# A change to a kernel

A Trainium2 kernel in raw Bass. Each change is traced through the code before it is run; then its result is given, and at the end why.

## The inputs

From the reference program:

~~~python
kernel_name = 'mk_decoder_preln_d1_seqx_r8_a07ee6'
~~~

The reference program's inputs, by name, type and shape:

~~~text
x: float32 [16, 128, 128]
ctx_1024: float32 [16, 128, 128]
fside_BxSxS2_0: float32 [16, 128, 128]
mask_BxS2_ik0: int32 [16, 128]
L0_attn_w_qkvb: float32 [3088, 128]
L0_attn_w_o: float32 [128, 1024]
L0_attn_ln_g: float32 [128]
L0_attn_ln_b: float32 [128]
L0_xattn_WQ_w: float32 [128, 128]
L0_xattn_WQ_b: float32 [128]
L0_xattn_WK_w: float32 [128, 128]
L0_xattn_WK_b: float32 [128]
L0_xattn_WV_w: float32 [128, 128]
L0_xattn_WV_b: float32 [128]
L0_xattn_WO_w: float32 [128, 128]
L0_xattn_WO_b: float32 [128]
L0_ffn_w_gate: float32 [512, 128]
L0_ffn_w_up: float32 [512, 128]
L0_ffn_w_down: float32 [128, 512]
~~~

## The kernel

This version passes the check below. Parts that the changes do not touch are left out, as marked.

~~~python
from contextlib import ExitStack
import concourse.bass as bass
import numpy as np
from concourse import mybir
ALU = mybir.AluOpType
ACT = mybir.ActivationFunctionType
AX_X = mybir.AxisListType.X
F32 = mybir.dt.float32
BF16 = mybir.dt.bfloat16
I32 = mybir.dt.int32
P = 128
T = 16
NB = 128
D = 128
H = 16
DH = 64
HC = 4
NC = H // HC
NP = HC // 2
# ... lines 20 to 25 left out
BT = B4 * T
KBW = B4 * 2 * T1
# ... lines 28 to 33 left out
FF = 512
LN_EPS = 1e-5
# ... lines 36 to 38 left out
ROUND = 12582912.0
def psum_uses():
    uses = [("xT", g) for g in range(4)] + [("beta",)]
    for c in range(NC + 1):
        if c < NC:
            uses += [("qk", c, n, p, a) for n in range(4) for p in range(NP) for a in range(2)]
        else:
            uses += [("xk", n) for n in range(4)]
        if c >= 1:
# ... lines 48 to 60 stand in the diff
def decoder_layer(nc, x, ctxT, fside, mask, maskT, wk, wq, wv, wbeta, wo, ln_g, ln_b,
                  xwq, xwk, xwv, xwo, xbq, xbk, xbv, xbo, wgate, wup, wdown, ident, sel, tri, out):
    USE = psum_uses()
    with ExitStack() as stack:
        def sb(name, shape, dt=F32):
            return stack.enter_context(nc.sbuf_tensor(name, shape, dt))
        def ps(name, shape):
            return stack.enter_context(nc.psum_tensor(name, shape, F32))
        def sem(name):
            return stack.enter_context(nc.semaphore(name))
        gram_dram = nc.dram_tensor("gram_scratch", (NC, 2, NB, T, RUN), F32, kind="Internal").ap()
        mem_dram = nc.dram_tensor("mem_scratch", (NC, NB, T, HC * T), F32, kind="Internal").ap()
        xs = sb("xs", [P, T, D])
        xn = sb("xn", [P, T, D])
# ... lines 75 to 82 left out
        xwq_s = sb("xwq_s", [P, D])
        xwk_s = sb("xwk_s", [P, D])
        xwv_s = sb("xwv_s", [P, D])
        xwo_s = sb("xwo_s", [P, D])
# ... lines 87 to 93 stand in the diff
        ones = sb("ones", [P, P])
        half = sb("half", [P, 4])
        stats = sb("stats", [P, T, 6])
        mv = sb("mv", [P, T, 2])
        rstd = sb("rstd", [P, T])
# ... lines 99 to 102 left out
        Kb = ra_[:, 0:8192].rearrange("p (t j k) -> p t j k", t=T, j=4)
        bias_s = ra_[:, 8192:10240].rearrange("p (t k) -> p t k", t=T)
        mrow = sb("mrow", [P, T, P])[:, :, :]
        ex = sb("ex", [P, 2, 512])
        rl = sb("rl", [P, 2, 512])
# ... lines 108 to 111 left out
        am = sb("am", [P, T, HC, T])
        tmp = sb("tmp", [P, 4 * 64])
        small = sb("small", [P, 8, T, HC])
        V = sb("V", [P, NG, HC * DH])
        mb = sb("mb", [P, NG, B8, HC * T])
        ot = sb("ot", [P, NP, T, NB])
        mb_flat = mb[:, :, :, :].rearrange("p a b c -> p (a b c)")
        QP = [ot[:, 0, :, :], ot[:, 1, :, :]] + [
            mb_flat[:, 2048 * k:2048 * k + 2048].rearrange("p (t q) -> p t q", t=T) for k in (1, 2)]
        pt = mb_flat[:, 0:2048].rearrange("p (j n) -> p j n", j=4)
        vp = V[:, :, :].rearrange("p a b -> p (a b)").rearrange("p (u h f) -> p u h f", u=2, h=H)
        tt = arena[:, 0:2 * H * P].rearrange("p (a h k) -> p a h k", a=2, h=H)
        pen = tt[:, 1, :, :]
        mx = sb("mx", [P, 2, H])
        rs = sb("rs", [P, 2, H])
        rden = sb("rden", [P, 2, H])
# ... lines 128 to 151 stand in the diff
        wqk_in = sem("wqk_in")
        w_in = sem("w_in")
        id_in = sem("id_in")
        c_in = sem("c_in")
        xw_in = sem("xw_in")
# ... lines 157 to 162 stand in the diff
        pool_step = sem("pool_step")
        ones_set = sem("ones_set")
        xn_ready = sem("xn_ready")
        var_ready = sem("var_ready")
        var_eps = sem("var_eps")
        rstd_ready = sem("rstd_ready")
# ... lines 169 to 179 left out
        apply_full = sem("apply_full")
# ... lines 181 to 185 left out
        s_full = sem("s_full")
        s_max = sem("s_max")
        t_exp = sem("t_exp")
        pt_full = sem("pt_full")
        pt_ev = [sem("pt_ev0"), sem("pt_ev1")]
        p_norm = sem("p_norm")
        rden_ready = sem("rden_ready")
# ... lines 193 to 207 stand in the diff
                    .rearrange("p q (b h s) -> p q b h s", b=B4, h=2)[:, :, :, e, :])
        def gram_copy(m, p, piece):
            q0, nq = PIECES[piece]
            g = 3 * (NP * m + p) + piece
            return (DG[:, m % 2, q0:q0 + nq, :, 2 * p:2 * p + 2, :].rearrange("p q b h s -> p (q b) (h s)"),
                    pg[:, g % 4, 0:nq * KBW].rearrange("p (r w) -> p r w", w=2 * T1))
        def drained(eng, use):
            eng.wait_ge(pj_free[USE[use] % 2], USE[use] // 2 + 1)
        def filled(eng, use):
            eng.wait_ge(pj_full, USE[use] + 1)
        block = stack.enter_context(nc.Block())
        @block.sync
        def _(sp):
            x_v = x.rearrange("t b d -> b t d")
            for g in range(4):
                sp.dma_start(xs[:, 4 * g:4 * g + 4, :], x_v[:, 4 * g:4 * g + 4, :]).then_inc(x_in[g], 16)
            sp.dma_start(id_s[:, :], ident).then_inc(id_in, 16)
# ... lines 225 to 230 stand in the diff
                         row_broadcast(tri, 2 * T * T)).then_inc(c_in, 16)
            for n, r in enumerate((ln_g, ln_b, xbv, xbo)):
                sp.dma_start(rows[:, n, :], row_broadcast(r, D)).then_inc(c_in, 16)
            sp.dma_start(cols[:, 0:1], xbq).then_inc(c_in, 16)
            sp.dma_start(cols[:, 1:2], xbk).then_inc(c_in, 16)
            sp.dma_start(sel_s[:, :], sel).then_inc(c_in, 16)
# ... lines 237 to 252 left out
            for c in range(NC):
# ... lines 254 to 272 left out
                if c == NC - 1:
                    filled(sp, ("qk", NC - 1, 3, NP - 1, 1))
                    sp.dma_start(ctx_s, ctxT).then_inc(ctx_in, 16)
                    sp.dma_start(bias_s, fside.rearrange("t q k -> q t k")).then_inc(bias_in, 16)
# ... lines 277 to 290 stand in the diff
        def _(pe):
            def take(use):
                n = USE[use]
                if n >= 2:
                    pe.wait_ge(pj_free[n % 2], n // 2)
                return bank(use)
# ... lines 297 to 356 left out
            def project_out(c):
                pe.wait_ge(apply_ev, 4 * NP * (c + 1))
                for g in range(4):
                    o = take(("wo", c, g))
                    for j in range(4):
                        for p in range(NP):
                            mm = nc.tensor.matmul(o[:, 128 * j:128 * j + 128], ot[:, p, 4 * g + j, :],
                                                  wo_s[:, NP * c + p, :], start=(p == 0), stop=(p == NP - 1))
                    mm.then_inc(pj_full, 1)
            for c in range(NC + 1):
                if c < NC:
                    units = [(n, p) for n in range(4) for p in range(NP)]
                    project_qk(c, *units[0])
                    for u, unit in enumerate(units):
# ... lines 371 to 376 stand in the diff
                    for n in range(4):
                        nc.tensor.matmul(take(("xk", n)), xwk_s[:, :], ctx_s[:, 512 * n:512 * n + 512],
                                         start=True, stop=True).then_inc(pj_full, 1)
# ... lines 380 to 383 left out
            for n in range(4):
# ... lines 385 to 389 left out
                mm.then_inc(pj_full, 1)
            for g in range(4):
                turn_rows("x1T", 1, g)
            for g in range(4):
                drained(pe, ("x1T", g))
                nc.tensor.matmul(take(("xq", g)), xwq_s[:, :], xT[:, 512 * g:512 * g + 512],
# ... lines 396 to 489 stand in the diff
                ins.then_inc(pj_free[USE[use] % 2], 1)
            for g in range(4):
                filled(act, ("xT", g))
                freed(nc.scalar.activation(
# ... lines 494 to 548 left out
            def place_queries(g):
                drained(act, ("xq", g))
                for j in range(2):
                    nc.scalar.activation(QP[j][:, 4 * g:4 * g + 4, :].rearrange("p t q -> p (t q)"), ex[:, g % 2, :],
# ... lines 553 to 626 stand in the diff
                v = xs[:, 4 * g:4 * g + 4, :]
                nc.gpsimd.tensor_tensor(v, v, rows[:, 1, :].unsqueeze(1).broadcast_to([P, 4, D]),
                                        ALU.add).then_inc(xs_biased, 1)
# ... lines 630 to 652 left out
            for ins in ((pen, mrow, mcol[:, :].unsqueeze(2).broadcast_to([P, T, P]), ALU.mult),
                        (bias_s, bias_s, pen, ALU.mult)):
                nc.gpsimd.tensor_tensor(ins[0], ins[1], ins[2], ins[3]).then_inc(pool_step, 1)
                steps += 1
                pool.wait_ge(pool_step, steps)
            nc.gpsimd.tensor_scalar(pen, pen, -1.0, -NEG, ALU.add, ALU.mult).then_inc(pool_step, 1)
            pool.wait_ge(pool_step, steps + 1)
# ... lines 660 to 668 stand in the diff
            for g in range(4):
                pool.wait_ge(xn_ready, 4 + g + 1)
# ... lines 671 to 684 stand in the diff
            norms = [0]
            def link(ins):
# ... lines 687 to 692 stand in the diff
                link(last)
                for t in range(4 * g, 4 * g + 4):
                    last = nc.vector.bn_aggr(mv[:, t, :], stats[:, t, :])
                last.then_inc(var_ready, 1)
                norms[0] += 1
                return norms[0]
            def normalise(dst, src, g, norm):
                dve.wait_ge(rstd_ready, norm)
                for t in range(4 * g, 4 * g + 4):
                    last = nc.vector.tensor_scalar(dst[:, t, :], src[:, t, :], mv[:, t, 0:1], rstd[:, t:t + 1],
                                                   ALU.subtract, ALU.mult)
                return last
            norm_of = []
            for g in range(5):
                if g < 4:
                    dve.wait_ge(x_in[g], 16)
                    norm_of.append(row_stats(xs, g))
# ... lines 710 to 716 stand in the diff
            link(nc.vector.tensor_scalar(beta[:, :, :], beta[:, :, :], 1.0, None, ALU.add))
            link(nc.vector.reciprocal(beta[:, :, :], beta[:, :, :]))
            def positive_features(c, n, p):
                u = NP * (4 * c + n) + p
# ... lines 721 to 744 left out
            def solve_start(c):
                dve.wait_ge(gh_in, 32 * (c + 1))
                if c >= 1:
                    dve.wait_ge(mt_sent, 16 * c)
                Hh, G = gh[:, 0, :, :, 0:T], gh[:, 1, :, :, 0:T]
                qsum, ksum = gh[:, 0, :, :, T], gh[:, 1, :, :, T]
                be = beta[:, :, HC * c:HC * c + HC]
                sht = "p s h t -> p t h s"
                def tri_of(k):
                    return tri_s[:, k, :, :].unsqueeze(2).broadcast_to(full)
                link(nc.vector.reciprocal(ra, ksum))
                link(nc.vector.tensor_tensor(am[:, :, :, :], tri_of(0), over_t(ra), ALU.mult))
                link(nc.vector.tensor_tensor(gm[:, :, :, :], G, am[:, :, :, :], ALU.mult))
                link(nc.vector.tensor_tensor(am[:, :, :, :], tri_of(1), over_t(ra), ALU.mult))
                link(nc.vector.tensor_tensor(yt[:, :, :, :].rearrange(sht), Hh, am[:, :, :, :], ALU.mult))
                nc.vector.tensor_reduce(kd, gm[:, :, :, :], AX_X, ALU.add)
                link(nc.vector.tensor_reduce(gam, yt[:, :, :, :].rearrange(sht), AX_X, ALU.add))
                if c >= 1:
                    add_projected(c - 1, 0)
                    add_projected(c - 1, 1)
                link(nc.vector.tensor_tensor(kd, kd, ra, ALU.mult))
                link(nc.vector.memset(kd[:, 0, :], 1.0))
                link(nc.vector.tensor_scalar(den, kd, MEM_EPS, None, ALU.add))
                nc.vector.reciprocal(u, den)
                link(nc.vector.scalar_tensor_tensor(out=gam, in0=qsum, scalar=MEM_EPS, in1=gam,
                                                    op0=ALU.mult, op1=ALU.add))
                link(nc.vector.reciprocal(gam, gam))
                nc.vector.tensor_scalar(gam, gam, MEM_SCALE, None, ALU.mult)
                link(nc.vector.tensor_tensor(r1, be, kd, ALU.mult))
                link(nc.vector.tensor_tensor(wm, r1, u, ALU.mult))
                link(nc.vector.tensor_tensor(rho, wm, u, ALU.mult))
                link(nc.vector.tensor_tensor(rho, rho, ra, ALU.mult))
                link(nc.vector.tensor_tensor(gm[:, :, :, :], gm[:, :, :, :],
                                             rho.unsqueeze(3).broadcast_to(full), ALU.mult))
# ... lines 779 to 791 left out
            def copy_values(c):
                for n in range(8):
                    use = ("v", c, n)
                    filled(dve, use)
                    nc.vector.tensor_copy(V[:, 2 * n:2 * n + 2, :].rearrange("p a b -> p (a b)"),
                                          bank(use)).then_inc(pj_free[USE[use] % 2], 1)
            def add_projected(c, g):
                use = ("wo", c, g)
# ... lines 800 to 820 stand in the diff
            solve_end(NC - 1)
            dve.wait_ge(bias_in, 32)
            nc.vector.tensor_scalar(mrow, mrow.bitcast(I32), 0.0, None, ALU.not_equal).then_inc(mask_ready, 1)
            copy_values(NC - 1)
            def attention_stats(g):
                drained(dve, ("wo", NC - 1, g))
# ... lines 827 to 870 left out
            for g in range(4):
# ... lines 872 to 881 left out
                for j in (2, 3):
                    last = nc.vector.tensor_scalar(
                        QP[j][:, 4 * g:4 * g + 4, :].rearrange("p t q -> p (t q)"), ex[:, g % 2, :],
                        sel_s[:, 4 + j:5 + j], None, ALU.mult)
                    last.then_inc(qp_ready[1], 1)
            dve.wait_ge(bias_ready, 1)
# ... lines 888 to 1000 stand in the diff
    a = {n: np.asarray(v) for n, v in inputs.items()}
    w = a["L0_attn_w_qkvb"].reshape(H, 3 * DH + 1, D)
# ... lines 1003 to 1039 left out
    for name, v in host.items():
        v = np.ascontiguousarray(v)
        arrays[f"in_{name}"] = v
        args.append(nc.dram_tensor(f"in_{name}", v.shape, mybir.dt.from_np(v.dtype), kind="ExternalInput").ap())
    args.append(nc.dram_tensor("out_0", (T, NB, D), F32, kind="ExternalOutput").ap())
# ... lines 1045 to 1047 left out
~~~

## The check

Each version is built for the chip and then run in the instruction-level simulator with its race detector on. The run must end, and the outputs must be finite and agree with the reference within bounds. A version can fail by a data race, a semaphore race, a deadlock, NaN or inf, wrong values, a read of memory that it has not written, or a refusal by the build. The simulator fills memory that was never written with NaN and refuses most reads of bytes that still belong to an earlier tile.

## Change 1, to the kernel above

~~~diff
--- before.py
+++ after.py
@@ -48,13 +48,6 @@
             uses += [("v", c - 1, n) for n in range(8)] + [("wo", c - 1, n) for n in range(4)]
     uses += [("xv", n) for n in range(4)]
     uses += [("x1T", g) for g in range(4)] + [("xq", g) for g in range(4)]
-    for i in range(T + 2):
-        if i >= 2:
-            uses.append(("xo", i - 2))
-        if 1 <= i <= T:
-            uses.append(("pv", i - 1))
-    uses += [("x2T", g) for g in range(4)]
-    uses += [("down", t) for t in range(T)]
     return {u: n for n, u in enumerate(uses)}
 def row_broadcast(dram, n):
     return bass.AP(tensor=dram.tensor, offset=0, ap=[[0, P], [1, n]])
@@ -87,7 +80,6 @@
         rows = sb("rows", [P, 4, D])
         cols = sb("cols", [P, 2])
         id_s = sb("id_s", [P, P])
-        id_b = sb("id_b", [P, P], BF16)
         sel_s = sb("sel_s", [P, 8])
         selb = sb("selb", [P, 4])
         tri_s = sb("tri_s", [P, 2, T, T])
@@ -128,24 +120,27 @@
         o2T = sb("o2T", [P, 2, D])
         mcol_i = sb("mcol_i", [P, T], I32)
         mcol = sb("mcol", [P, T])
-        wgu_f = mb_flat[:, 6144:6144 + 2 * FF].rearrange("p (a n) -> p a n", a=2)
-        wd_f = mb_flat[:, 7168:7168 + FF].rearrange("p (a n) -> p a n", a=4)
+        ot_flat = ot[:, :, :, :].rearrange("p a t b -> p (a t b)")
+        wgu_f = ot_flat[:, 0:2 * FF].rearrange("p (a n) -> p a n", a=2)
+        wd_f = ot_flat[:, 2 * FF:3 * FF].rearrange("p (a n) -> p a n", a=4)
         wgu_b = sb("wgu_b", [P, 2, FF], BF16)
         wd_b = sb("wd_b", [P, 4, D], BF16)
         wsum = sb("wsum", [P, 3])
         wmean = sb("wmean", [P, 3])
         wsc = sb("wsc", [P, 3])
-        fq = sb("fq", [P, 6, T])
-        xqb = sb("xqb", [P, 4, D], BF16)
-        xqT = ex[:, :, :].rearrange("p a n -> p (a n)").bitcast(BF16).rearrange("p (t k) -> p t k", t=T)
-        hs = tt[:, 0, :, :].rearrange("p h k -> p (h k)").rearrange("p (a n) -> p a n", n=FF)
-        gs = tt[:, 1, :, :].rearrange("p h k -> p (h k)").rearrange("p (a n) -> p a n", n=FF)
-        hq = rl[:, 0, :].bitcast(BF16).rearrange("p (a n) -> p a n", a=2)
-        hT = rl[:, 1, :].bitcast(BF16).rearrange("p (a n) -> p a n", a=2)
+        wgu2 = sb("wgu2", [P, 1])
+        fq = sb("fq", [P, 4, T])
         hqs = sb("hqs", [P, 2, 4])
+        th = ex
+        hh = rl
+        am_b = am[:, :, :, :].rearrange("p s h t -> p (s h t)").bitcast(BF16)
+        hT = am_b[:, 0:2 * FF].rearrange("p (a n) -> p a n", a=2)
+        xqT = am_b[:, 2 * FF:2 * FF + 2 * P].rearrange("p (a n) -> p a n", a=2)
         pj = ps("pj", [P, 2, 512])
         pg = ps("pg", [P, 4, 512])
         pa = ps("pa", [P, 2, 512])
+        p_pv = pj[:, 0, 0:D]
+        p_xo, p_xT, p_dn = (pj[:, 1, D * k:D * k + D] for k in range(3))
         def bank(use):
             return pj[:, USE[use] % 2, :]
         x_in = [sem(f"x_in{g}") for g in range(4)]
@@ -157,6 +152,7 @@
         ctx_in = sem("ctx_in")
         fw_in = sem("fw_in")
         bias_in = sem("bias_in")
+        wmean_full = sem("wmean_full")
         pj_full = sem("pj_full")
         pj_free = [sem("pj_free0"), sem("pj_free1")]
         dve_step = sem("dve_step")
@@ -193,15 +189,22 @@
         qp_ready = [sem("qp_ready0"), sem("qp_ready1")]
         vp_zero = sem("vp_zero")
         vp_ready = sem("vp_ready")
-        wq_ready = sem("wq_ready")
         wsum_ready = sem("wsum_ready")
-        fx_ready = sem("fx_ready")
+        o2T_ready = sem("o2T_ready")
+        pv_full = sem("pv_full")
+        xo_full = sem("xo_full")
+        xo_added = sem("xo_added")
+        xq_ready = sem("xq_ready")
+        xT_full = sem("xT_full")
+        xT_ready = sem("xT_ready")
         gu_full = sem("gu_full")
-        silu_ready = sem("silu_ready")
         gu_free = sem("gu_free")
+        tanh_ready = sem("tanh_ready")
         hq_ready = sem("hq_ready")
         hT_full = sem("hT_full")
         hT_ready = sem("hT_ready")
+        dn_full = sem("dn_full")
+        dn_added = sem("dn_added")
         out_sent = sem("out_sent")
         def keys_apart(e, slot, q):
             return (KQ[64 * e:64 * e + 64, slot, q, 2 * BT:KQW]
@@ -225,6 +228,9 @@
             sp.dma_start(wb_s[:, :], wbeta).then_inc(wqk_in, 16)
             sp.dma_start(wqk_s[:, :, 0, :], wq).then_inc(wqk_in, 16)
             sp.dma_start(wqk_s[:, :, 1, :], wk).then_inc(wqk_in, 16)
+            sp.dma_start(wgu_f[:, 0, :], wgate).then_inc(fw_in, 16)
+            sp.dma_start(wgu_f[:, 1, :], wup).then_inc(fw_in, 16)
+            sp.dma_start(wd_f[:, :, :], wdown).then_inc(fw_in, 16)
             sp.dma_start(wv_s[:, :], wv).then_inc(w_in, 16)
             sp.dma_start(wo_s[:, :, :], wo).then_inc(w_in, 16)
             sp.dma_start(tri_s[:, :, :, :].rearrange("p a t s -> p (a t s)"),
@@ -277,14 +283,9 @@
                     sp.dma_start(mrow.rearrange("p t k -> p (t k)").bitcast(I32),
                                  row_broadcast(mask, T * NB)).then_inc(bias_in, 16)
             send_matrices(NC - 1)
-            sp.wait_ge(apply_full, 4 * NP * NC)
-            sp.dma_start(wgu_f[:, 0, :], wgate).then_inc(fw_in, 16)
-            sp.dma_start(wgu_f[:, 1, :], wup).then_inc(fw_in, 16)
-            sp.dma_start(wd_f[:, :, :], wdown).then_inc(fw_in, 16)
             out_v = out.rearrange("t b d -> b t d")
             for g in range(4):
-                for t in range(4 * g, 4 * g + 4):
-                    drained(sp, ("down", t))
+                sp.wait_ge(dn_added, 4 * g + 4)
                 sp.dma_start(out_v[:, 4 * g:4 * g + 4, :], xs[:, 4 * g:4 * g + 4, :]).then_inc(out_sent, 16)
             sp.wait_ge(out_sent, 64)
         @block.tensor
@@ -371,6 +372,11 @@
                         if u + 1 < len(units):
                             project_qk(c, *units[u + 1])
                         grams(c, *unit)
+                    if c == 0:
+                        pe.wait_ge(wsum_ready, 1)
+                        pe.wait_ge(ones_set, 2)
+                        nc.tensor.matmul(pa[:, 0, 0:3], ones[:, :], wsum[:, :],
+                                         start=True, stop=True).then_inc(wmean_full, 1)
                 else:
                     pe.wait_ge(ctx_in, 16)
                     pe.wait_ge(xw_in, 64)
@@ -396,94 +402,89 @@
                                  start=True, stop=True).then_inc(pj_full, 1)
             for n in range(4):
                 drained(pe, ("xk", n))
-            for i in range(T + 2):
+            for g in range(4):
+                drained(pe, ("xq", g))
+            for i in range(T + 5):
+                t, tx, tg, td = i - 1, i - 2, i - 3, i - 4
+                here, before = i < T, 1 <= i <= T
                 def scores(j):
-                    if i >= 1:
-                        pe.wait_ge(t_exp, 4 * (i - 1) + j + 1)
-                    nc.tensor.matmul(pg[:, j, :], QP[j][:, i, :], Kb[:, i, :, :],
+                    n = 4 * i + j
+                    if n >= 2:
+                        pe.wait_ge(t_exp, n - 1)
+                    nc.tensor.matmul(pg[:, j % 2, :], QP[j][:, i, :], Kb[:, i, :, :],
                                      start=True, stop=True).then_inc(s_full, 1)
                 def turn_probs(j):
-                    n = 4 * (i - 1) + j
-                    pe.wait_ge(p_norm, n + 1)
-                    if n >= 2:
-                        pe.wait_ge(pt_ev[j % 2], n // 2)
+                    pe.wait_ge(p_norm, 4 * t + j + 1)
+                    if t >= 1 or j >= 2:
+                        pe.wait_ge(pt_ev[j % 2], 2 * t + j // 2)
                     for h in range(4):
                         mm = nc.tensor.transpose(pa[:, j % 2, 128 * h:128 * h + 128],
-                                                 tt[:, (i - 1) % 2, 4 * j + h, :], id_s[:, :])
+                                                 tt[:, t % 2, 4 * j + h, :], id_s[:, :])
                     mm.then_inc(pt_full, 1)
                 def weigh_values(j):
-                    t = i - 1
-                    o = take(("pv", t)) if j == 0 else bank(("pv", t))
-                    pe.wait_ge(pt_ev[j % 2], (4 * t + j) // 2 + 1)
+                    pe.wait_ge(pt_ev[j % 2], 2 * t + j // 2 + 1)
                     for h in range(4 * j, 4 * j + 4):
-                        mm = nc.tensor.matmul(o[:, 0:128], vp[:, t % 2, h, :], pt[:, j, 128 * (h % 4):128 * (h % 4) + 128],
+                        mm = nc.tensor.matmul(p_pv, vp[:, t % 2, h, :], pt[:, j, 128 * (h % 4):128 * (h % 4) + 128],
                                               start=(h == 0), stop=(h == H - 1))
                     return mm
-                here, before = i < T, 1 <= i <= T
                 if here:
                     if i % 4 == 0:
                         for e in range(2):
                             pe.wait_ge(qp_ready[e], 2 * (i // 4 + 1))
                     scores(0)
                     scores(1)
-                if i >= 2:
-                    t = i - 2
-                    o = take(("xo", t))
-                    drained(pe, ("pv", t))
-                    nc.tensor.matmul(o[:, 0:128], o2T[:, t % 2, :], xwo_s[:, :],
-                                     start=True, stop=True).then_inc(pj_full, 1)
+                if 1 <= td <= T:
+                    pe.wait_ge(dn_added, td)
+                if 0 <= tg < T:
+                    pe.wait_ge(xq_ready, tg + 1)
+                    if tg >= 1:
+                        pe.wait_ge(xo_added, tx)
+                    nc.tensor.transpose(p_xT, xn[:, tg, :], id_s[:, :]).then_inc(xT_full, 1)
+                if 0 <= tx < T:
+                    pe.wait_ge(o2T_ready, tx + 1)
+                    if tx >= 1:
+                        pe.wait_ge(xo_added, tx)
+                    nc.tensor.matmul(p_xo, o2T[:, tx % 2, :], xwo_s[:, :], start=True, stop=True).then_inc(xo_full, 1)
                 if before:
                     turn_probs(0)
                     turn_probs(1)
+                if 0 <= tg < T:
+                    pe.wait_ge(xT_ready, tg + 1)
+                    if tg >= 1:
+                        pe.wait_ge(gu_free, tg)
+                    for k in range(2):
+                        mm = nc.tensor.matmul(pg[:, 2 + k, :], xqT[:, tg % 2, :], wgu_b[:, k, :],
+                                              start=True, stop=True)
+                    mm.then_inc(gu_full, 1)
                 if here:
                     scores(2)
                     scores(3)
                 if before:
-                    pe.wait_ge(vp_ready, i)
+                    if t >= 1:
+                        pe.wait_ge(o2T_ready, t)
+                    pe.wait_ge(vp_ready, t + 1)
                     weigh_values(0)
                     turn_probs(2)
                     weigh_values(1)
                     turn_probs(3)
                     weigh_values(2)
-                    weigh_values(3).then_inc(pj_full, 1)
-            pe.wait_ge(wsum_ready, 1)
-            pe.wait_ge(ones_set, 2)
-            nc.tensor.matmul(pg[:, 3, 0:3], ones[:, :], wsum[:, :], start=True, stop=True).then_inc(s_full, 1)
-            pe.wait_ge(wq_ready, 1)
-            for g in range(4):
-                pe.wait_ge(fx_ready, g + 1)
-                o = take(("x2T", g))[:, 0:256].bitcast(BF16)
-                for j in range(4):
-                    mm = nc.tensor.transpose(o[:, 128 * j:128 * j + 128], xqb[:, j, :], id_b[:, :])
-                mm.then_inc(pj_full, 1)
-            for i in range(T + 2):
-                if i < T:
-                    if i % 4 == 0:
-                        drained(pe, ("x2T", i // 4))
-                    if i >= 2:
-                        pe.wait_ge(gu_free, i - 1)
-                    for k in range(2):
-                        mm = nc.tensor.matmul(pg[:, 2 * (i % 2) + k, :], xqT[:, i, :], wgu_b[:, k, :],
-                                              start=True, stop=True)
-                    mm.then_inc(gu_full, 1)
-                if 1 <= i <= T:
-                    t = i - 1
-                    pe.wait_ge(hq_ready, t + 1)
-                    if t >= 2:
-                        pe.wait_ge(hT_ready, t - 1)
-                    o = pa[:, t % 2, 0:256].bitcast(BF16)
+                if 0 <= td < T:
+                    pe.wait_ge(hq_ready, td + 1)
+                    pe.wait_ge(pt_ev[0], 2 * min(t + 1, T))
                     for k in range(4):
-                        mm = nc.tensor.transpose(o[:, 128 * k:128 * k + 128],
-                                                 hq[:, t % 2, 128 * k:128 * k + 128], id_b[:, :])
+                        mm = nc.tensor.transpose(pa[:, 0, 128 * k:128 * k + 128],
+                                                 hh[:, td % 2, 128 * k:128 * k + 128], id_s[:, :])
                     mm.then_inc(hT_full, 1)
-                if i >= 2:
-                    t = i - 2
-                    pe.wait_ge(hT_ready, t + 1)
-                    o = take(("down", t))
+                if before:
+                    weigh_values(3).then_inc(pv_full, 1)
+                if 0 <= td < T:
+                    pe.wait_ge(hT_ready, td + 1)
+                    pe.wait_ge(xT_ready, min(tg + 1, T))
+                    pe.wait_ge(xo_added, min(tx + 1, T))
                     for k in range(4):
-                        mm = nc.tensor.matmul(o[:, 0:128], hT[:, t % 2, 128 * k:128 * k + 128], wd_b[:, k, :],
+                        mm = nc.tensor.matmul(p_dn, hT[:, td % 2, 128 * k:128 * k + 128], wd_b[:, k, :],
                                               start=(k == 0), stop=(k == 3))
-                    mm.then_inc(pj_full, 1)
+                    mm.then_inc(dn_full, 1)
         @block.scalar
         def _(act):
             def freed(ins, use):
@@ -553,74 +554,73 @@
                                          ACT.Copy, scale=sel_s[:, 4 + j:5 + j]).then_inc(qp_ready[0], 1)
             for g in range(4):
                 place_queries(g)
-            for i in range(T + 2):
+            for i in range(T + 5):
+                t, tg, td = i - 1, i - 3, i - 4
+                here, before = i < T, 1 <= i <= T
                 def exps(j):
                     act.wait_ge(s_max, 4 * i + j + 1)
                     if i >= 2:
                         act.wait_ge(pt_full, 4 * (i - 2) + j + 1)
                     for h in range(4 * j, 4 * j + 4):
                         last = nc.scalar.activation(
-                            tt[:, i % 2, h, :], pg[:, j, 128 * (h % 4):128 * (h % 4) + 128], ACT.Exp,
+                            tt[:, i % 2, h, :], pg[:, j % 2, 128 * (h % 4):128 * (h % 4) + 128], ACT.Exp,
                             bias=mx[:, i % 2, h:h + 1], scale=-1.0, accum_out=rs[:, i % 2, h:h + 1])
                     last.then_inc(t_exp, 1)
                 def copy_probs(j):
-                    t = i - 1
                     act.wait_ge(pt_full, 4 * t + j + 1)
                     if t >= 1:
-                        filled(act, ("pv", t - 1))
+                        act.wait_ge(pv_full, t)
                     nc.scalar.activation(pt[:, j, :], pa[:, 0, :], ACT.Copy).then_inc(pt_ev[0], 1)
-                here, before = i < T, 1 <= i <= T
+                if 0 <= tg < T:
+                    act.wait_ge(xT_full, tg + 1)
+                    if tg + 1 < T:
+                        act.wait_ge(xo_full, tg + 2)
+                    if tg >= 2:
+                        act.wait_ge(gu_full, tg - 1)
+                    nc.scalar.activation(xqT[:, tg % 2, :], p_xT, ACT.Copy, bias=-ROUND).then_inc(xT_ready, 1)
                 if here:
                     exps(0)
-                    exps(1)
                 if before:
                     copy_probs(0)
+                if here:
+                    exps(1)
+                if 0 <= tg < T:
+                    act.wait_ge(gu_full, tg + 1)
+                    if tg >= 2:
+                        act.wait_ge(gu_free, tg - 1)
+                    nc.scalar.activation(th[:, tg % 2, :], pg[:, 2, :], ACT.Tanh,
+                                         scale=fq[:, 2, tg:tg + 1]).then_inc(tanh_ready, 1)
                 if here:
                     exps(2)
                 if before:
                     copy_probs(2)
                 if here:
                     exps(3)
+                if 0 <= td < T:
+                    act.wait_ge(hT_full, td + 1)
+                    if td >= 2:
+                        act.wait_ge(dn_full, td - 1)
+                    nc.scalar.activation(hT[:, td % 2, :], pa[:, 0, :], ACT.Copy, bias=-ROUND).then_inc(hT_ready, 1)
                 if before:
-                    t = i - 1
-                    filled(act, ("pv", t))
+                    act.wait_ge(pv_full, t + 1)
                     if t >= 2:
-                        filled(act, ("xo", t - 2))
-                    freed(nc.scalar.activation(o2T[:, t % 2, :], bank(("pv", t))[:, 0:128], ACT.Copy), ("pv", t))
-            for g in range(4):
-                filled(act, ("x2T", g))
-                freed(nc.scalar.activation(xqT[:, 4 * g:4 * g + 4, :].rearrange("p t k -> p (t k)"),
-                                           bank(("x2T", g))[:, 0:256].bitcast(BF16), ACT.Copy), ("x2T", g))
-            for i in range(T + 1):
-                if i < T:
-                    act.wait_ge(gu_full, i + 1)
-                    if i >= 2:
-                        act.wait_ge(gu_free, i - 1)
-                    nc.scalar.activation(gs[:, i % 2, :], pg[:, 2 * (i % 2), :], ACT.Silu,
-                                         scale=fq[:, 2, i:i + 1]).then_inc(silu_ready, 1)
-                if i >= 1:
-                    t = i - 1
-                    act.wait_ge(hT_full, t + 1)
-                    if t >= 2:
-                        filled(act, ("down", t - 2))
-                    nc.scalar.activation(hT[:, t % 2, :], pa[:, t % 2, 0:256].bitcast(BF16),
-                                         ACT.Copy).then_inc(hT_ready, 1)
+                        act.wait_ge(xo_full, t - 1)
+                    nc.scalar.activation(o2T[:, t % 2, :], p_pv, ACT.Copy).then_inc(o2T_ready, 1)
         @block.gpsimd
         def _(pool):
             norms = [0]
-            def inverse_std(groups):
-                for g in groups:
-                    norms[0] += 1
-                    pool.wait_ge(var_ready, norms[0])
-                    r = rstd[:, 4 * g:4 * g + 4]
-                    nc.gpsimd.tensor_scalar(r, mv[:, 4 * g:4 * g + 4, 1], LN_EPS, 1.0,
-                                            ALU.add, ALU.mult).then_inc(var_eps, 1)
-                    pool.wait_ge(var_eps, norms[0])
-                    nc.gpsimd.tensor_tensor(r, r, half[:, :], ALU.pow).then_inc(rstd_ready, 1)
+            def inverse_std(t0, n):
+                norms[0] += 1
+                pool.wait_ge(var_ready, norms[0])
+                r = rstd[:, t0:t0 + n]
+                nc.gpsimd.tensor_scalar(r, mv[:, t0:t0 + n, 1], LN_EPS, 1.0, ALU.add, ALU.mult).then_inc(var_eps, 1)
+                pool.wait_ge(var_eps, norms[0])
+                nc.gpsimd.tensor_tensor(r, r, half[:, 0:n], ALU.pow).then_inc(rstd_ready, 1)
             nc.gpsimd.memset(ones[:, :], 1.0).then_inc(ones_set, 1)
             nc.gpsimd.memset(half[:, :], -0.5).then_inc(ones_set, 1)
             pool.wait_ge(ones_set, 2)
-            inverse_std(range(4))
+            for g in range(4):
+                inverse_std(4 * g, 4)
             pool.wait_ge(c_in, 144)
             for g in range(4):
                 pool.wait_ge(xn_ready, g + 1)
@@ -660,9 +660,9 @@
             nc.gpsimd.tensor_tensor(bias_s, bias_s, pen, ALU.add).then_inc(bias_ready, 1)
             for g in range(5):
                 if g < 4:
-                    inverse_std([g])
+                    inverse_std(4 * g, 4)
                 if g >= 1:
-                    inverse_std([g - 1])
+                    inverse_std(4 * g - 4, 4)
                 if g == 0:
                     pool.wait_ge(apply_full, 4 * NP * NC)
                     nc.gpsimd.memset(vp, 0.0).then_inc(vp_zero, 1)
@@ -671,14 +671,16 @@
                 v = xs[:, 4 * g:4 * g + 4, :]
                 nc.gpsimd.tensor_tensor(v, v, rows[:, 3, :].unsqueeze(1).broadcast_to([P, 4, D]),
                                         ALU.add).then_inc(xs_biased, 1)
-            for t in range(T):
+            for t in range(T + 3):
                 for j in range(4):
-                    pool.wait_ge(rden_ready, 4 * t + j + 1)
-                    v = tt[:, t % 2, 4 * j:4 * j + 4, :]
-                    nc.gpsimd.tensor_tensor(
-                        v, v, rden[:, t % 2, 4 * j:4 * j + 4].unsqueeze(2).broadcast_to([P, 4, P]),
-                        ALU.mult).then_inc(p_norm, 1)
-            inverse_std(range(4))
+                    if t < T:
+                        pool.wait_ge(rden_ready, 4 * t + j + 1)
+                        v = tt[:, t % 2, 4 * j:4 * j + 4, :]
+                        nc.gpsimd.tensor_tensor(
+                            v, v, rden[:, t % 2, 4 * j:4 * j + 4].unsqueeze(2).broadcast_to([P, 4, P]),
+                            ALU.mult).then_inc(p_norm, 1)
+                    if j == 0 and 2 <= t < T + 2:
+                        inverse_std(t - 2, 1)
         @block.vector
         def _(dve):
             count = [0]
@@ -687,6 +689,12 @@
                 count[0] += 1
                 ins.then_inc(dve_step, 1)
                 dve.wait_ge(dve_step, count[0])
+            def mark(ins):
+                count[0] += 1
+                ins.then_inc(dve_step, 1)
+                return count[0]
+            def after(n):
+                dve.wait_ge(dve_step, n)
             def row_stats(src, g):
                 for t in range(4 * g, 4 * g + 4):
                     last = nc.vector.bn_stats(stats[:, t, :], src[:, t, :])
@@ -710,7 +718,6 @@
                 if g >= 1:
                     normalise(xn, xs, g - 1, norm_of[g - 1]).then_inc(xn_ready, 1)
             dve.wait_ge(c_in, 144)
-            link(nc.vector.tensor_copy(id_b[:, :], id_s[:, :]))
             link(nc.vector.tensor_scalar(mcol[:, :], mcol_i[:, :], 0.0, None, ALU.not_equal))
             nc.vector.tensor_scalar(selb[:, :], sel_s[:, 0:4], cols[:, 1:2], None, ALU.mult).then_inc(selb_ready, 1)
             drained(dve, ("beta",))
@@ -800,21 +807,47 @@
                 filled(dve, use)
                 v = xn[:, 4 * g:4 * g + 4, :].rearrange("p t d -> p (t d)")
                 nc.vector.tensor_tensor(v, bank(use), v, ALU.add).then_inc(pj_free[USE[use] % 2], 1)
+            weights = ((wgu_f[:, 0, :], wgu_b[:, 0, :]), (wgu_f[:, 1, :], wgu_b[:, 1, :]),
+                       (wd_f[:, :, :].rearrange("p a b -> p (a b)"), wd_b[:, :, :].rearrange("p a b -> p (a b)")))
+            def sum_weights():
+                dve.wait_ge(fw_in, 48)
+                for k, (w, _b) in enumerate(weights):
+                    last = nc.vector.tensor_reduce(wsum[:, k:k + 1], w, AX_X, ALU.add, apply_absolute_value=True)
+                last.then_inc(wsum_ready, 1)
+            def quantise_weights():
+                dve.wait_ge(wmean_full, 1)
+                link(nc.vector.tensor_scalar(wmean[:, :], pa[:, 0, 0:3], 1.0 / (FF * D), 1e-5, ALU.mult, ALU.max))
+                nc.vector.tensor_scalar(wgu2[:, :], wmean[:, 0:1], wmean[:, 1:2], 0.5, ALU.mult, ALU.mult)
+                link(nc.vector.reciprocal(wsc[:, :], wmean[:, :]))
+                for k, (w, _b) in enumerate(weights):
+                    last = nc.vector.tensor_scalar(w, w, wsc[:, k:k + 1], 1.0, ALU.mult, ALU.min)
+                link(last)
+                for w, _b in weights:
+                    last = nc.vector.tensor_scalar(w, w, -1.0, ROUND, ALU.max, ALU.add)
+                link(last)
+                for w, b in weights:
+                    last = nc.vector.tensor_scalar(b, w, ROUND, None, ALU.subtract)
+                link(last)
             for c in range(NC):
                 units = [(n, p) for n in range(4) for p in range(NP)]
                 positive_features(c, *units[0])
+                if c == 0:
+                    sum_weights()
                 for k, unit in enumerate(units):
                     if k + 1 < len(units):
                         positive_features(c, *units[k + 1])
                     copy_grams(c, *unit)
+                    if c == 1 and k == 0:
+                        solve_start(0)
                     if c >= 1 and 1 <= k <= 5:
                         solve_columns(T - 1 - 3 * (k - 1), T - 3 - 3 * (k - 1))
                     if c >= 1 and k == 5:
                         solve_end(c - 1)
-                if c >= 1:
+                if c == 0:
+                    quantise_weights()
+                else:
                     copy_values(c - 1)
-                solve_start(c)
-                if c >= 1:
+                    solve_start(c)
                     add_projected(c - 1, 2)
                     add_projected(c - 1, 3)
             solve_columns(T - 1, 1)
@@ -888,113 +921,117 @@
             dve.wait_ge(vp_zero, 1)
             drained(dve, ("xv", 3))
             dve.wait_ge(xs_biased, 8)
-            for i in range(T + 2):
+            for i in range(T + 6):
+                t, tx, tg, td = i - 1, i - 2, i - 3, i - 5
+                here, before, row, gate = i < T, 1 <= i <= T, 0 <= tx < T, 0 <= tg < T
                 def largest(j):
                     dve.wait_ge(s_full, 4 * i + j + 1)
                     for h in range(4):
-                        hh = 4 * j + h
-                        s = pg[:, j, 128 * h:128 * h + 128]
-                        last = nc.vector.tensor_tensor_reduce(s, s, bias_s[:, i, :], -1.0, 3.0e38,
-                                                              ALU.add, ALU.min, mx[:, i % 2, hh:hh + 1])
+                        s = pg[:, j % 2, 128 * h:128 * h + 128]
+                        last = nc.vector.tensor_tensor_reduce(s, s, bias_s[:, i, :], -1.0, 3.0e38, ALU.add, ALU.min,
+                                                              mx[:, i % 2, 4 * j + h:4 * j + h + 1])
                     last.then_inc(s_max, 1)
                 def invert_sums(j):
                     dve.wait_ge(t_exp, 4 * i + j + 1)
                     r = slice(4 * j, 4 * j + 4)
                     nc.vector.reciprocal(rden[:, i % 2, r], rs[:, i % 2, r]).then_inc(rden_ready, 1)
                 def copy_probs(j):
-                    t = i - 1
                     dve.wait_ge(pt_full, 4 * t + j + 1)
                     if t >= 1:
-                        filled(dve, ("pv", t - 1))
+                        dve.wait_ge(pv_full, t)
                     nc.vector.tensor_copy(pt[:, j, :], pa[:, 1, :]).then_inc(pt_ev[1], 1)
-                here, before = i < T, 1 <= i <= T
-                if here:
-                    for j in range(3):
-                        largest(j)
-                    invert_sums(0)
-                    largest(3)
-                    invert_sums(1)
+                if 0 <= td < T:
+                    dve.wait_ge(dn_full, td + 1)
+                    nc.vector.scalar_tensor_tensor(out=xs[:, td, :], in0=p_dn, scalar=hqs[:, td % 2, 3:4],
+                                                   in1=xs[:, td, :], op0=ALU.mult, op1=ALU.add).then_inc(dn_added, 1)
+                if here:
+                    largest(0)
+                    largest(1)
                 if before:
                     copy_probs(1)
+                if row:
+                    dve.wait_ge(xo_full, tx + 1)
+                    if tx >= 1:
+                        dve.wait_ge(xT_ready, tx)
+                    nc.vector.tensor_tensor(xs[:, tx, :], p_xo, xs[:, tx, :], ALU.add).then_inc(xo_added, 1)
+                    dve.wait_ge(xo_added, tx + 1)
+                    k = mark(nc.vector.bn_stats(stats[:, tx, :], xs[:, tx, :]))
+                if here:
+                    invert_sums(0)
+                if row:
+                    after(k)
+                    nc.vector.bn_aggr(mv[:, tx, :], stats[:, tx, :]).then_inc(var_ready, 1)
+                    norms[0] += 1
+                if here:
+                    largest(2)
+                    invert_sums(1)
+                if row:
+                    y = xn[:, tx, :]
+                    a127, inv, fg, fgu = (fq[:, k, tx:tx + 1] for k in range(4))
+                    dve.wait_ge(rstd_ready, norms[0])
+                    kx = mark(nc.vector.tensor_scalar(y, xs[:, tx, :], mv[:, tx, 0:1], rstd[:, tx:tx + 1],
+                                                      ALU.subtract, ALU.mult))
+                if here:
+                    largest(3)
+                if gate:
+                    h = hh[:, tg % 2, :]
+                    raw, amax, scale, down = (hqs[:, tg % 2, k:k + 1] for k in range(4))
+                    dve.wait_ge(tanh_ready, tg + 1)
+                    if tg >= 2:
+                        dve.wait_ge(hT_full, tg - 1)
+                    kh = mark(nc.vector.scalar_tensor_tensor(out=h, in0=th[:, tg % 2, :], scalar=1.0,
+                                                             in1=pg[:, 2, :], op0=ALU.add, op1=ALU.mult))
+                if row:
+                    after(kx)
+                    kx = mark(nc.vector.tensor_reduce(a127, y, AX_X, ALU.max, apply_absolute_value=True))
+                if gate:
+                    after(kh)
+                    nc.vector.tensor_tensor(h, h, pg[:, 3, :], ALU.mult).then_inc(gu_free, 1)
+                if row:
+                    after(kx)
+                    kx = mark(nc.vector.tensor_scalar(a127, a127, 1e-5, 1.0 / 127.0, ALU.max, ALU.mult))
                 if here:
                     invert_sums(2)
+                if gate:
+                    dve.wait_ge(gu_free, tg + 1)
+                    kh = mark(nc.vector.tensor_reduce(raw, h, AX_X, ALU.max, apply_absolute_value=True))
+                if row:
+                    after(kx)
+                    kx = mark(nc.vector.reciprocal(inv, a127))
+                if gate:
+                    after(kh)
+                    kh = mark(nc.vector.tensor_scalar(amax, raw, fq[:, 3, tg:tg + 1], 1e-5, ALU.mult, ALU.max))
+                if row:
+                    nc.vector.tensor_scalar(fg, a127, wmean[:, 0:1], 0.5, ALU.mult, ALU.mult)
+                    nc.vector.tensor_scalar(fgu, a127, a127, wgu2[:, :], ALU.mult, ALU.mult)
+                    after(kx)
+                    kx = mark(nc.vector.tensor_scalar(y, y, inv, 127.0, ALU.mult, ALU.min))
+                if gate:
+                    after(kh)
+                    kh = mark(nc.vector.reciprocal(scale, amax))
+                    nc.vector.tensor_scalar(down, amax, wmean[:, 2:3], 1.0 / 127.0, ALU.mult, ALU.mult)
                 if before:
                     copy_probs(3)
+                if gate:
+                    after(kh)
+                    kh = mark(nc.vector.tensor_scalar(scale, scale, fq[:, 3, tg:tg + 1], 127.0, ALU.mult, ALU.mult))
+                if row:
+                    after(kx)
+                    nc.vector.tensor_scalar(y, y, -128.0, ROUND, ALU.max, ALU.add).then_inc(xq_ready, 1)
+                if gate:
+                    after(kh)
+                    kh = mark(nc.vector.tensor_scalar(h, h, scale, 127.0, ALU.mult, ALU.min))
                 if here:
                     invert_sums(3)
                     if i >= 2:
-                        filled(dve, ("pv", i - 2))
+                        dve.wait_ge(pv_full, i - 1)
                     v = vp[:, i % 2, 0, 0:DK]
                     nc.vector.tensor_copy(
                         bass.AP(tensor=v.tensor, offset=v.offset, ap=[v.ap[0], [D + DK, H], [1, DK]]),
                         vx[:, i, :].rearrange("p (h e) -> p h e", e=DK)).then_inc(vp_ready, 1)
-                if i >= 2:
-                    t = i - 2
-                    use = ("xo", t)
-                    filled(dve, use)
-                    nc.vector.tensor_tensor(xs[:, t, :], bank(use)[:, 0:128], xs[:, t, :],
-                                            ALU.add).then_inc(pj_free[USE[use] % 2], 1)
-            for t in (T - 2, T - 1):
-                drained(dve, ("xo", t))
-            dve.wait_ge(fw_in, 48)
-            weights = ((wgu_f[:, 0, :], wgu_b[:, 0, :]), (wgu_f[:, 1, :], wgu_b[:, 1, :]),
-                       (wd_f[:, :, :].rearrange("p a b -> p (a b)"), wd_b[:, :, :].rearrange("p a b -> p (a b)")))
-            for k, (w, _b) in enumerate(weights):
-                last = nc.vector.tensor_reduce(wsum[:, k:k + 1], w, AX_X, ALU.add, apply_absolute_value=True)
-            last.then_inc(wsum_ready, 1)
-            dve.wait_ge(s_full, 4 * T + 1)
-            link(nc.vector.tensor_scalar(wmean[:, :], pg[:, 3, 0:3], 1.0 / (FF * D), 1e-5, ALU.mult, ALU.max))
-            link(nc.vector.reciprocal(wsc[:, :], wmean[:, :]))
-            for k, (w, _b) in enumerate(weights):
-                last = nc.vector.tensor_scalar(w, w, wsc[:, k:k + 1], 1.0, ALU.mult, ALU.min)
-            link(last)
-            for w, _b in weights:
-                last = nc.vector.tensor_scalar(w, w, -1.0, ROUND, ALU.max, ALU.add)
-            link(last)
-            for w, b in weights:
-                last = nc.vector.tensor_scalar(b, w, ROUND, None, ALU.subtract)
-            last.then_inc(wq_ready, 1)
-            for g in range(4):
-                link(normalise(xn, xs, g, row_stats(xs, g)))
-                r = slice(4 * g, 4 * g + 4)
-                y = xn[:, r, :]
-                link(nc.vector.tensor_reduce(fq[:, 0, r], y, AX_X, ALU.max, apply_absolute_value=True))
-                link(nc.vector.tensor_scalar(fq[:, 0, r], fq[:, 0, r], 1e-5, 1.0 / 127.0, ALU.max, ALU.mult))
-                link(nc.vector.reciprocal(fq[:, 1, r], fq[:, 0, r]))
-                nc.vector.tensor_scalar(fq[:, 2, r], fq[:, 0, r], wmean[:, 0:1], None, ALU.mult)
-                nc.vector.tensor_scalar(fq[:, 3, r], fq[:, 0, r], wmean[:, 1:2], None, ALU.mult)
-                for t in range(4 * g, 4 * g + 4):
-                    last = nc.vector.tensor_scalar(xn[:, t, :], xn[:, t, :], fq[:, 1, t:t + 1], 127.0,
-                                                   ALU.mult, ALU.min)
-                link(last)
-                link(nc.vector.tensor_scalar(y, y, -128.0, ROUND, ALU.max, ALU.add))
-                if g >= 1:
-                    filled(dve, ("x2T", g - 1))
-                nc.vector.tensor_scalar(xqb[:, :, :], y, ROUND, None, ALU.subtract).then_inc(fx_ready, 1)
-            for i in range(T + 2):
-                if i < T:
-                    h = hs[:, i % 2, :]
-                    s = hqs[:, i % 2, :]
-                    dve.wait_ge(silu_ready, i + 1)
-                    nc.vector.scalar_tensor_tensor(out=h, in0=pg[:, 2 * (i % 2) + 1, :], scalar=fq[:, 3, i:i + 1],
-                                                   in1=gs[:, i % 2, :], op0=ALU.mult, op1=ALU.mult).then_inc(gu_free, 1)
-                    dve.wait_ge(gu_free, i + 1)
-                    link(nc.vector.tensor_reduce(s[:, 0:1], h, AX_X, ALU.max, apply_absolute_value=True))
-                    link(nc.vector.tensor_scalar(s[:, 0:1], s[:, 0:1], 1e-5, 1.0 / 127.0, ALU.max, ALU.mult))
-                    link(nc.vector.reciprocal(s[:, 1:2], s[:, 0:1]))
-                    nc.vector.tensor_scalar(s[:, 2:3], s[:, 0:1], wmean[:, 2:3], None, ALU.mult)
-                    link(nc.vector.tensor_scalar(h, h, s[:, 1:2], 127.0, ALU.mult, ALU.min))
-                    link(nc.vector.tensor_scalar(h, h, -128.0, ROUND, ALU.max, ALU.add))
-                    if i >= 2:
-                        dve.wait_ge(hT_full, i - 1)
-                    nc.vector.tensor_scalar(hq[:, i % 2, :], h, ROUND, None, ALU.subtract).then_inc(hq_ready, 1)
-                if i >= 1 and i - 1 < T:
-                    t = i - 1
-                    use = ("down", t)
-                    filled(dve, use)
-                    nc.vector.scalar_tensor_tensor(out=xs[:, t, :], in0=bank(use)[:, 0:128],
-                                                   scalar=hqs[:, t % 2, 2:3], in1=xs[:, t, :],
-                                                   op0=ALU.mult, op1=ALU.add).then_inc(pj_free[USE[use] % 2], 1)
+                if gate:
+                    after(kh)
+                    nc.vector.tensor_scalar(h, h, -128.0, ROUND, ALU.max, ALU.add).then_inc(hq_ready, 1)
 def kernel(**inputs):
     import concourse.bacc as bacc
     from concourse.bass_utils import run_bass_kernel_spmd
~~~

### Trace

1. Hunks in order.
- `psum_uses` loses pv, xo, x2T and down, all at its tail.
- `id_b` goes; `wgu_f`/`wd_f` move from `mb_flat` to `ot_flat[0:1536]`.
- `wgu2`, `fq[P,4,T]`, `th=ex`, `hh=rl`; `hT`/`xqT` become bf16 views of `am`. `p_pv` lies in pj bank 0; `p_xo`, `p_xT`, `p_dn` share pj bank 1.
- Semaphores change, net eight more.
- SP loads the FFN weights early; output waits `dn_added`.
- PE adds a wmean matmul into `pa[:,0,0:3]` at c=0; its tail becomes one T+5 loop.
- ACT merges its loops and uses Tanh. Pool uses `inverse_std(t0,n)` per row.
- DVE gets `mark`/`after`, early weight quantisation, `solve_start(0)` inside c=1, and a T+6 loop.

2. USE numbers: the removed entries come last, so earlier indices keep their values. `drained(pe, ("xq", g))` for g=0..3 covers the final uses of both pj banks before `p_pv` and `p_xo` are written.

3. Weights in `ot`: could an apply result land there before quantising ends? DVE waits `fw_in` 48, reduces, and `quantise_weights` ends in `link(last)` at c=0. `solve_start(0)` follows on DVE, at c=1 k=0. Applying chunk 0 needs the solved matrices, so it comes later. The `apply_ev` writers are left out, but `ot` feeds `project_out`, and its values derive from that solve. The views need 1536 of 4096 words.

4. The wmean matmul: PE waits `wsum_ready` 1, issued by DVE after its first features, and `ones_set` 2. DVE waits `wmean_full` only after its last c=0 gram copy, which PE's grams feed first. There is no cycle. The link on `wmean` precedes `wsc`, and `wgu2` is older than the linked reciprocal.

5. Moving `solve_start(0)`: `solve_columns` for chunk 0 starts at c=1, k=1, after it. For c=1..3 `solve_start(c)` still closes the chunk, with projections 0 and 1 inside and 2 and 3 after. SP's gram traffic is left out; nothing printed makes the c=1 unit-0 copy need the solve of 0.

6. Bank 1 is the densest place. The Trainium skill's PSUM page says two engines on one bank and quadrant collide even when both read.
- i=2: PE writes xo 0; no transpose exists. DVE reads it and posts `xo_added` 1.
- i=3: PE's transpose tg=0 waits `xq_ready` 1, later in DVE order than that read. PE then writes xo 1. ACT waits `xT_full` 1 and `xo_full` 2, so PE is done before ACT reads. DVE waits `xT_ready` 1 before reading xo 1, so the two readers never meet.
- i=4: the transpose waits `xo_added` 2. The down matmul td=0 waits `xT_ready` 2 and `xo_added` 3, so both reads are over.
- i=5: `dn_added` 1 gates the next writes; DVE does that addition first in its own i=5.
- i=18: tg=15, no xo, ACT skips `xo_full`; down 14 waits `xT_ready` 16 and `xo_added` 16.
- i=19: down 15; DVE adds it at i=20.
The down group's four matmuls are consecutive, so no other start in that bank clears its written-bits midway.

7. Bank `pa[:,0]`: hT transposes wait `pt_ev[0] >= 2*min(t+1, T)`, both ACT copies of this row. The next `turn_probs(0)` follows PE's `hT_ready` td+1. At i=4, t=3, the value is 8, two copies for each of four rows. ACT's `copy_probs(2)` stands before its hT step, so that wait is reachable.

8. Score banks: scores n waits `t_exp` n-1, so exp n-2 on the same bank is done. i=0, j=2 needs `t_exp` 1. DVE does `largest(0)`, `largest(1)`, later `largest(2)`; ACT does exps(0) before anything needing scores(2). Banks 2 and 3: gate matmuls wait `gu_free` tg; DVE reads bank 2 only after `tanh_ready`, so ACT has left it.

9. Cyclic wait in a middle trip, i=8? PE scores 0,1 need exps of row 7. Transpose 5 needs `xq_ready` 6, from DVE trip 7. xo 6 needs `o2T_ready` 7, from ACT trip 7. ACT's first wait is then met. Gate 5 follows; scores(2) needs exps(0); scores(3) needs exps(1), both before ACT's tanh. DVE's `largest(3)` precedes its tanh wait. `copy_probs(3)` needs turn 3, and PE reaches it before hT td=4, whose `hq_ready` 5 came in DVE trip 7. `weigh_values(3)` precedes PE's wait on `hT_ready`, and ACT does hT before `pv_full`. All waits point backwards.

10. Pool: at pool t=2, j=0 needs `rden_ready` 9, from DVE trip 2 `invert_sums(0)`; then `inverse_std(0,1)` needs the bn_aggr just after it. DVE waits `rstd_ready` later. Last, t=17 handles row 15. The four old final norms go on both sides and 16 replace them.

11. DVE chains. Row: stats, aggr, normalise, reduce, scale, reciprocal, clip and round each have an `after` between producer and consumer. `fg` and `fgu` read `a127` after its scaling mark. Gate: `kh` and `gu_free` link each step; `down` reads `amax` after its mark. The `hqs` slot is read for td at the start of trip td+5, before row td+2 overwrites it. The VectorE page warns that program order does not make a dependent read safe; the waits are present here, and values from earlier trips have later marks already waited for.

12. Buffer reuse: `xqT` waits `gu_full` tg-1; `th` waits `gu_free` tg-1; `hh` waits `hT_full` tg-1; `hT` waits `dn_full` td-1; `o2T` waits `xo_full` t-1; all name the use two rows back. `ex` as `th`: DVE's `QP[2]`, `QP[3]` placement precedes its `xq_ready`, which leads through PE to ACT's tanh. The `am` view needs 1280 of 2048 bf16.

13. Arithmetic: is Silu matched? z·sigmoid(z) = z/2·(1+tanh(z/2)); `fg` holds half the gate scale. h is raw (1+th)·g·u, and `fgu` = a127²·wm0·wm1/2 supplies the rest. scale = 127·fgu/amax and down = amax·wm2/127 agree with the old formulas. The transposed values are ROUND+integer in fp32; ACT's fp32 bias -ROUND recovers integers up to 128, exact in bf16.

14. Operands: each DVE instruction has at most one PSUM tensor input, Pool touches none, and matmul pairs are fp32 or bf16 throughout. SBUF use falls.

15. Forecast: a pass. The riskiest access is bank 1, read by both ACT and DVE; `dve.wait_ge(xT_ready, tx)` and ACT's `xo_full` wait close it. The remaining doubt is the left-out SP and apply lines and the immediate bias on Copy.

Verdict before the run: it passes the check (chance of passing: 83 in 100).

### Result

The version passed the check.

## Why change 1 passed

A near version failed with a data race:

~~~text
PsumBankConflict: PSUM bank conflict (core 0): DVE READ(pj) and the earlier Activation READ(pj) both use PSUM bank 1, partitions 0-31, and nothing orders them: the earlier instruction is Activation instruction #296 and engine DVE is only synchronized with Activation instructions through #295.
Prior Instruction I-3360 : ACT Activation wait:S[xT_full]>=1 out=[dt.bfloat16@am_set+1024:[[2048, 128], [1, 128]]] in=[dt.float32@pj_set+640:[[1024, 128], [1, 128]], -12582912, 1, 0] func=ActivationFunctionType.Copy  update:S[xT_ready]++1
[cut]
~~~

From that version to this one:

~~~diff
--- before.py
+++ after.py
@@ -434,4 +434,11 @@
                     scores(0)
                     scores(1)
+                if 1 <= td <= T:
+                    pe.wait_ge(dn_added, td)
+                if 0 <= tg < T:
+                    pe.wait_ge(xq_ready, tg + 1)
+                    if tg >= 1:
+                        pe.wait_ge(xo_added, tx)
+                    nc.tensor.transpose(p_xT, xn[:, tg, :], id_s[:, :]).then_inc(xT_full, 1)
                 if 0 <= tx < T:
                     pe.wait_ge(o2T_ready, tx + 1)
@@ -439,9 +446,4 @@
                         pe.wait_ge(xo_added, tx)
                     nc.tensor.matmul(p_xo, o2T[:, tx % 2, :], xwo_s[:, :], start=True, stop=True).then_inc(xo_full, 1)
-                if 0 <= tg < T:
-                    pe.wait_ge(xq_ready, tg + 1)
-                    if tg >= 1:
-                        pe.wait_ge(xT_ready, tg)
-                    nc.tensor.transpose(p_xT, xn[:, tg, :], id_s[:, :]).then_inc(xT_full, 1)
                 if before:
                     turn_probs(0)
@@ -478,6 +480,6 @@
                 if 0 <= td < T:
                     pe.wait_ge(hT_ready, td + 1)
-                    if td >= 1:
-                        pe.wait_ge(dn_added, td)
+                    pe.wait_ge(xT_ready, min(tg + 1, T))
+                    pe.wait_ge(xo_added, min(tx + 1, T))
                     for k in range(4):
                         mm = nc.tensor.matmul(p_dn, hT[:, td % 2, 128 * k:128 * k + 128], wd_b[:, k, :],
@@ -572,4 +574,6 @@
                 if 0 <= tg < T:
                     act.wait_ge(xT_full, tg + 1)
+                    if tg + 1 < T:
+                        act.wait_ge(xo_full, tg + 2)
                     if tg >= 2:
                         act.wait_ge(gu_full, tg - 1)
@@ -948,4 +952,6 @@
                 if row:
                     dve.wait_ge(xo_full, tx + 1)
+                    if tx >= 1:
+                        dve.wait_ge(xT_ready, tx)
                     nc.vector.tensor_tensor(xs[:, tx, :], p_xo, xs[:, tx, :], ALU.add).then_inc(xo_added, 1)
                     dve.wait_ge(xo_added, tx + 1)
~~~

The easiest place to break is PSUM bank 1, where `p_xo`, `p_xT` and `p_dn` share one pj bank and both ACT and DVE read it. The Trainium skill's PSUM page gives the rule: two engines on one bank and quadrant at once collide, two readers included, even at disjoint columns.

The near version's message names ACT reading `pj_set+640`. That is 512+128, so `p_xT`, and `wait:S[xT_full]>=1` makes it row 0. The DVE instruction is not named; it is likely the `p_xo` read of tx=1 in trip 3. There PE issued xo 1 and then transpose 0. DVE waited only `xo_full` 2 and ACT only `xT_full` 1, so nothing ordered the two reads.

In this version `dve.wait_ge(xT_ready, tx)` makes that DVE read wait for `xT_ready` 1, which the ACT copy itself posts. The transpose now goes first, after `pe.wait_ge(xo_added, tx)` from tg=1 on, so earlier xo reads are finished. `act.wait_ge(xo_full, tg + 2)` holds ACT until PE's xo write has completed. The order in the bank is therefore PE's two writes, ACT's read, DVE's read. No cycle follows: ACT's wait needs only PE work whose inputs come from earlier trips, apart from `dn_added`, which DVE posts first in its own trip after waiting only for the previous trip's down matmuls.

On a chip. No chip run of this version is shown, and a pass in the simulator leaves that open.

The trace in hindsight. Step 6 decided it: it applied the two-reader rule to bank 1 and closed the pair that the near version's message reports, with `xT_ready` 1 and `xo_full` 2. Its trips 2 to 5, 18 and 19 recount correctly.

Step 11 is false in one detail: "each have an `after` between producer and consumer". The normalise after `bn_aggr` has none; `dve.wait_ge(rstd_ready, norms[0])` orders it, through Pool's wait on `var_ready`.

Steps 3 and 5 rested partly on left-out apply and SP lines. The pass settles those doubts for the simulated run, as well as step 15's doubt over the bias on Copy as far as build and simulator go.

To carry over. When PSUM outputs with different reader engines are packed into one bank and quadrant, order every pair of readers on different engines as well as each write against each read. Disjoint columns do not separate them.
